# A change to a kernel

A Trainium2 kernel in raw Bass. Each change is traced through the code before it is run; then its result is given, and at the end why.

## The inputs

The reference program's inputs, by name, type and shape:

~~~text
L0_attn_x: float32 [4, 1024, 256]
L0_attn_norm1_w: float32 [256]
L0_attn_Wx: float32 [256, 256]
L0_attn_Wy: float32 [256, 256]
L0_attn_conv_w: float32 [4, 256]
L0_attn_conv_b: float32 [256]
L0_attn_Wi: float32 [256, 256]
L0_attn_Wa: float32 [256, 256]
L0_attn_lam: float32 [256]
L0_attn_Wo: float32 [256, 256]
L0_attn_norm2_w: float32 [256]
L0_attn_Wg: float32 [256, 1024]
L0_attn_Wu: float32 [256, 1024]
L0_attn_Wd: float32 [1024, 256]
L0_ffn_W1: float32 [256, 1024]
L0_ffn_b1: float32 [1024]
L0_ffn_W2: float32 [1024, 256]
L0_ffn_b2: float32 [256]
~~~

## The kernel

This version passes the check below. Parts that the changes do not touch are left out, as marked.

~~~python
from contextlib import ExitStack
import concourse.bass as bass
from concourse import mybir
FP32 = mybir.dt.float32
FP32R = mybir.dt.float32r
ACT = mybir.ActivationFunctionType
ALU = mybir.AluOpType
P = 128
T = 512
TT = T // P
TAPS = 4
LOOKBACK = TAPS - 1
RMS_EPS = 1e-6
LN_EPS = 1e-5
C_CONST = 8.0
GATE_FLOOR = 1e-12
SLOTS = 2
LAG_UP = 11
FROM = 14
DMA = 16
BLOCK = 32
def griffin_mlp_kernel(nc, x, norm1_w, Wx, Wy, conv_w, conv_b, Wi, Wa, lam, Wo, norm2_w, Wg, Wu, Wd,
                       W1, b1, W2, b2, out):
    B, S, D = x.shape
    H = Wg.shape[1]
    KD = D // P
    KH = H // P
    PAIRS = TT // 2
    CHUNKS = B * S // T
    UNITS = CHUNKS * KH
    assert S == 2 * T and KD == 2 and 2 * D == T and KH == 8
    x_dram = x.rearrange("b s d -> (b s) d").rearrange("(c t p) d -> c p t d", t=TT, p=P)
    out_dram = out.rearrange("b s d -> (b s) d").rearrange("(c t p) d -> c p t d", t=2, p=P)
    ctx = ExitStack()
    with ctx:
        def sb(name, shape, dt=FP32):
            return ctx.enter_context(nc.sbuf_tensor(name, shape, dt))
        def sem(name):
            return ctx.enter_context(nc.semaphore(name))
        dram = {"x": Wx, "y": Wy, "a": Wa, "i": Wi, "o": Wo, "g": Wg, "u": Wu, "d": Wd, "1": W1, "2": W2}
        w_hi, w_lo = {}, {}
        for n, w in dram.items():
            w_hi[n] = sb(f"w_{n}_hi", [P, w.shape[0] // P, w.shape[1]], FP32R)
            w_lo[n] = sb(f"w_{n}_lo", [P, w.shape[0] // P, w.shape[1]], FP32R)
        WIDTH = KD * H
        raw_of = {}
        with nc.sbuf_tensor("first_tT", [P, 2, KD, T], FP32) as raw:
            first_tT = [raw[:, c, :, :] for c in range(2)]
        with nc.sbuf_tensor("t_blocks", [P, KD, T], FP32) as t_blocks, nc.sbuf_tensor("t_raw", [P, KD, T], FP32) as t_raw:
            pass
        tT_hi = sb("tT_hi", [P, KD, T], FP32R)
        tT_lo = sb("tT_lo", [P, KD, T], FP32R)
        with nc.sbuf_tensor("u_blocks", [P, KD, T], FP32) as u_blocks, nc.sbuf_tensor("u_raw", [P, KD, T], FP32) as u_raw:
            pass
        mT_hi = sb("mT_hi", [P, KD, T], FP32R)
        mT_lo = sb("mT_lo", [P, KD, T], FP32R)
        with nc.sbuf_tensor("raw_xyai", [P, 4, KD * D], FP32) as raw:
            for at, n in enumerate("xyai"):
                raw_of[n] = raw[:, at, :]
        x1T_hi = sb("x1T_hi", [P, KD, T], FP32R)
        x1T_lo = sb("x1T_lo", [P, KD, T], FP32R)
        uT_hi = sb("uT_hi", [P, KD, T], FP32R)
        uT_lo = sb("uT_lo", [P, KD, T], FP32R)
        xs = [sb(f"xs{i}", [P, TT, D]) for i in range(2)]
        h1 = [sb("h1_0", [P, TT, D])]
        with nc.sbuf_tensor("raw_o", [P, KD * D], FP32) as raw:
            raw_of["o"] = raw[:, :]
        h1.append(sb("h1_1", [P, TT, D]))
        rows = [sb("row0", [P, TT, D])]
        with nc.sbuf_tensor("raw_1", [P, H], FP32) as raw:
            raw_1 = [raw[:, :]]
        rows.append(sb("row1", [P, TT, D]))
        normed = sb("normed", [P, TT, D])
        xb = sb("xb", [P, KD, T])
        decay = sb("decay", [P, KD, T])
        inp = sb("inp", [P, KD, T])
        gy = sb("gy", [P, KD, T])
        sb("units_gap", [P, 24])
        with nc.sbuf_tensor("raw_gud", [P, 3, WIDTH], FP32) as raw:
            for at, n in enumerate("gud"):
                raw_of[n] = raw[:, at, :]
            raw_1.append(raw[:, 1, H:2 * H])
            raw_of["2"] = raw[:, 2, :]
        gu_raw = sb("gu_raw", [P, SLOTS, T])
# ... lines 85 to 92 stand in the diff
        vecs = sb("vecs", [P, NV])
        ident = sb("ident", [P, P])
        b2_rows = sb("b2_rows", [P, D])
        minus_half = sb("minus_half", [P, TT])
        ln_eps = sb("ln_eps", [P, 1])
        rms_eps = sb("rms_eps", [P, 1])
        half_c = sb("half_c", [P, KD])
        sp = sb("sp", [P, 5, KD])
        ss1 = sb("ss1", [P, TT])
        ss2 = sb("ss2", [P, TT])
        rstd1 = sb("rstd1", [P, TT])
        rstd2 = sb("rstd2", [P, TT])
        ln_stats = [sb(f"ln_stats{i}", [P, TT, 6]) for i in range(2)]
        ln_mv = [sb(f"ln_mv{i}", [P, TT, 2]) for i in range(2)]
        ln_rstd = [sb(f"ln_rstd{i}", [P, TT]) for i in range(2)]
        xv = sb("xv", [P, KD, LOOKBACK + T])
        xtail = sb("xtail", [P, KD, LOOKBACK])
        h_last = sb("h_last", [P, KD])
        psum = [ctx.enter_context(nc.psum_tensor(f"psum{i}", [P, T], FP32)) for i in range(8)]
        GATE, UP, DOWN, SECOND, MIX = 0, 1, 2, 4, 6
        lams = vecs[:, VECS["lam"]:VECS["lam"] + KD]
        above, e, z, s, poly = (sp[:, i, :] for i in range(5))
        series = (1.0, 0.33333157340931463, 0.2001245514372712, 0.13980301338895737, 0.14089167624969626)
        LAM_STEPS = 8
        def vec(name, m):
            return vecs[:, VECS[name] + m:VECS[name] + m + 1]
        pieces = {"x": 2, "y": 2, "a": 1, "i": 1, "o": 1, "g": 2, "u": 2, "d": 2, "1": 2, "2": 2}
        def piece(ap, n, k):
            width = KD * dram[n].shape[1] * (dram[n].shape[0] // D) // pieces[n]
            return ap[:, k * width:(k + 1) * width]
        def raw_piece(n, k):
            return raw_1[k] if n == "1" else piece(raw_of[n], n, k)
        def flat(tensor):
            return tensor[:, :, :].rearrange("p k n -> p (k n)")
        def pair_of(tile, q):
            return tile[:, 2 * q:2 * q + 2, :].rearrange("p t d -> p (t d)")
        PACED = 2 * FROM - LAG_UP
        ASIDE = (1, 3, 5, 9, 11, 13)
        def second_units(r):
            if r < FROM:
                return ()
            if r < PACED:
                return (2 * (r - FROM), 2 * (r - FROM) + 1)
            return (r - LAG_UP,)
        def gate_bank(r):
            if r < PACED:
                return psum[SECOND] if r in ASIDE else psum[GATE]
            return psum[(r + 1) % 2]
        def up_bank(r):
            if r < PACED:
                return psum[SECOND + 1] if r in ASIDE else psum[UP]
            return psum[r % 2]
        def mlp_bank(w):
            return psum[w % 2]
        def x_squares(c):
            return c + 2
        def u_tiles(c):
            return TT * c + 1
        def h1_squares(c):
            return c + 2 + min(c, 1)
        def first_span(h):
            return slice(h * (T // 2 - LOOKBACK), (h + 1) * (T // 2))
        def first_x_bank(m, h, reach=0):
            at = h * LOOKBACK - reach
            return psum[2 * m + h][:, at:at + T // 2]
        def half(q):
            return slice(q * (T // 2), (q + 1) * (T // 2))
        def pair_bank(bank, q):
            return psum[bank + q][:, :].rearrange("p (f t) -> p f t", f=KD)
        def taps_done(c, step, m):
            return m * LOOKBACK + step + 1 if c == 0 else 6 * c + step * KD + m + 1
        BLOCKWISE = 3
        GROUPS = P // BLOCK
        def in_order(ap):
            return ap.rearrange("p (i t s) -> p t i s", i=GROUPS, t=TT)
        def by_token(ap):
            return ap.rearrange("p (t i s) -> p t i s", i=GROUPS, t=TT)
        def blocks_at(ap, rows, cols):
            return ap.rearrange("p (k g a) -> p k g a", k=KD, g=GROUPS)[rows * BLOCK:(rows + 1) * BLOCK, :, cols, :]
        def move_block(queue, src, dst, moved, i, j):
# ... lines 173 to 265 left out
        uT_hi_ready = sem("uT_hi_ready")
        uT_lo_ready = sem("uT_lo_ready")
# ... lines 268 to 274 left out
        s1_ready = sem("s1_ready")
# ... lines 276 to 305 left out
        def _(sync):
# ... lines 307 to 324 left out
            def move_t(c):
                sync.wait_ge(t_blocks_ready, KD * (c - BLOCKWISE + 1))
# ... lines 327 to 332 left out
            def move_e(c):
                sync.wait_ge(e_blocks_ready, KD * (c + 1))
                sync.wait_ge(s1_ready, 2 * (c + 2))
# ... lines 336 to 341 left out
            def move_u(c):
                sync.wait_ge(u_blocks_ready, KD * (c - BLOCKWISE + 1))
# ... lines 344 to 362 left out
            for c in range(2, CHUNKS):
# ... lines 364 to 374 left out
                if c >= BLOCKWISE:
# ... lines 376 to 395 left out
        def _(pe):
# ... lines 397 to 458 left out
                for h in range(2):
                    for m in range(KD):
                        if m == 0 and h == 1:
                            pe.wait_ge(vecs_ready, 1)
                        cols = first_span(h)
                        for k in range(KD):
                            if m == 0:
                                pe.wait_ge(first_tT_ready[h], k + 1)
                            last = nc.tensor.matmul(psum[2 * m + h][:, 0:cols.stop - cols.start],
                                                    raw_weight("x")[:, k, m * P:(m + 1) * P],
                                                    first_tT[0][:, k, cols], start=(k == 0), stop=(k == KD - 1))
                        last.then_inc(half_wx_done if h == 0 else wx_done, 1)
            def second_x(m, k):
                pe.wait_ge(second_tT_ready[k], 1)
                if k == 0:
                    pe.wait_ge(tanh_i_ready, KD)
                last = raw_step(psum[MIX + m][:, :], "x", m, k, first_tT[1])
                if k == KD - 1:
                    last.then_inc(wx_done, 1)
            def half_step(bank, n, k, h, moving):
                for m in range(KD):
                    last = nc.tensor.matmul(pair_bank(bank, h)[:, m, :], raw_weight(n)[:, k, m * P:(m + 1) * P],
                                            moving[:, k, half(h)], start=(k == 0 and m == 0), stop=(k == KD - 1),
                                            skip_group_check=True)
                return last
            def first_gates(h):
                pe.wait_ge(w_loaded["a"], DMA)
                pe.wait_ge(w_loaded["i"], DMA)
                steps = [("a", 0), ("i", 0), ("a", 1), ("i", 1)] if h == 0 else [("a", 0), ("a", 1), ("i", 0), ("i", 1)]
                for n, k in steps:
                    pe.wait_ge(half_taps_added if h == 0 else taps_added, taps_done(0, LOOKBACK - 1, k))
                    last = half_step(SECOND if n == "a" else MIX, n, k, h, xb)
                    if k == KD - 1:
                        last.then_inc(wa_done if n == "a" else wi_done, 1)
            def first_y(h):
                for k in range(KD):
                    last = half_step(DOWN, "y", k, h, first_tT[0])
                last.then_inc(wy_done, 1)
            def first_out(q):
                pe.wait_ge(tanh_a_ready, q + 1)
                pe.wait_ge(hy_ready, q + 1)
                for k in range(KD):
                    for tt in (2 * q, 2 * q + 1):
                        last = nc.tensor.matmul(half_bank(SECOND, tt), gy[:, k, toks(tt)], raw_weight("o")[:, k, :],
                                                start=k == 0 and tt % 2 == 0, stop=k == KD - 1,
                                                skip_group_check=True)
                last.then_inc(wo_done, 1)
            def mix_x(c, ms=range(KD)):
                pe.wait_ge(tT_lo_ready, 2 * (c - 2) + 2)
                for m in ms:
                    if c != BLOCKWISE:
                        pe.wait_ge(h1_ready, 2 * (c - 1) + m + 1)
                    product(psum[MIX + m][:, :], "x", m, tT_hi, tT_lo).then_inc(wx_done, 1)
            def mix_decay(c, bank=MIX):
                pe.wait_ge(xb_lo_ready, 2 * (c - 1) + 2)
                for m in range(KD):
                    product(psum[bank + m][:, :], "a", m, mT_hi, mT_lo).then_inc(wa_done, 1)
            def mix_input(c, bank=MIX):
                for m in range(KD):
                    if bank == MIX:
                        pe.wait_ge(tanh_a_ready, 2 * c + m + 1)
                    product(psum[bank + m][:, :], "i", m, mT_hi, mT_lo).then_inc(wi_done, 1)
            def mix_y(c, bank=MIX):
                for m in range(KD):
                    if bank == MIX:
                        pe.wait_ge(tanh_i_ready, 2 * c + m + 1)
                    product(psum[bank + m][:, :], "y", m, tT_hi, tT_lo).then_inc(wy_done, 1)
            def mix_out(c, bank=MIX, qs=range(PAIRS)):
                pe.wait_ge(hy_lo_ready, 2 * (c - 1) + 2)
                for tt in range(2 * qs[0], 2 * qs[-1] + 2):
                    for k in range(KD):
                        last = product_by_tokens(half_bank(bank, tt), "o", k, mT_hi[:, k, toks(tt)],
                                                 mT_lo[:, k, toks(tt)], k == 0 and tt % 2 == 0, k == KD - 1)
                    if tt % 2:
                        last.then_inc(wo_done, 1)
            def transpose_u(c):
                pe.wait_ge(u_ready, u_tiles(c))
                transposed(normed, uT_done)
            def first_transpose_x1():
                pe.wait_ge(x1_ready, TT)
# ... lines 539 to 555 stand in the diff
                elif r > PACED:
                    pe.wait_ge(gu_ready, r)
                elif r >= 2:
                    pe.wait_ge(gelu_ready, r if r in (KH - 1, KH) or r > FROM else r - 1)
                    if r > FROM:
# ... lines 561 to 567 stand in the diff
                last.then_inc(gate_done, 1)
            def up(r):
                m = r % KH
                if r == 0:
                    split_done("u")
                if r > PACED:
                    pe.wait_ge(gelu_ready, r)
                    pe.wait_ge(hid_hi_ready, r - LAG_UP)
                elif r >= 2:
                    pe.wait_ge(gu_ready, r if r in (KH - 1, KH) or r > FROM else r - 1)
                    if r > FROM:
                        pe.wait_ge(hid_hi_ready, 2 * (r - FROM))
                product(up_bank(r)[:, :], "u", m, uT_hi, uT_lo).then_inc(up_done, 1)
            def down(r):
                c, m = divmod(r, KH)
                pe.wait_ge(gu_lo_ready, r + 1)
                if r == 0:
                    pe.wait_ge(gy_ready, 2 * KD)
                elif m == 0:
                    pe.wait_ge(s1_ready, 2 * c)
                for tt in range(TT):
                    last = product_by_tokens(half_bank(DOWN, tt), "d", m, gu_hi[:, r % SLOTS, toks(tt)],
                                             gu_lo[:, r % SLOTS, toks(tt)], m == 0 and tt % 2 == 0, m == KH - 1)
                last.then_inc(d_done, 1)
            def step_up(i):
                q, m = divmod(i, KH)
                if m == 0:
                    pe.wait_ge(x1T_lo_ready, 2 * LAST + q + 1)
                if i < 2:
                    pe.wait_ge(hid_hi_ready, UNITS - KH - 1 + i)
                elif i == 3:
                    pe.wait_ge(x1T_lo_ready, 2 * LAST + 2)
                elif i >= 4:
                    pe.wait_ge(step_hi_ready, i - 3)
                cols = slice(m * P, (m + 1) * P)
                for k in range(KD):
                    nc.tensor.matmul(step_bank(i), w_hi["1"][:, k, cols], x1T_hi[:, k, half(q)], start=(k == 0),
                                     stop=False)
                    nc.tensor.matmul(step_bank(i), w_hi["1"][:, k, cols], x1T_lo[:, k, half(q)], start=False,
                                     stop=False)
                    last = nc.tensor.matmul(step_bank(i), w_lo["1"][:, k, cols], x1T_hi[:, k, half(q)], start=False,
                                            stop=(k == KD - 1))
                last.then_inc(step_w1_done, 1)
            def step_tile(i, tt):
                m = i % KH
                at = step_cols(i).start + tt % 2 * P
                first = m == 0 and tt in (0, TT - 1)
                return product_by_tokens(last_sum(tt), "2", m, hid_hi[:, i % SLOTS, at:at + P],
                                         hid_lo[:, i % SLOTS, at:at + P], first, m == KH - 1)
            def step_down(i):
                pe.wait_ge(step_lo_ready, i + 1)
                if i == 0:
                    pe.wait_ge(s1_ready, 2 * CHUNKS)
                if i == KH:
                    pe.wait_ge(s2_ready, 2 * LAST)
                for tt in (0, 1) if i < KH else (2, 3):
                    last = step_tile(i, tt)
                last.then_inc(step_e_done, 1)
            def last_second():
                for w in range(UNITS - LAG_UP, UNITS - KH):
                    mlp_up(w)
                    mlp_down(w - 1)
                for q in range(PAIRS):
                    pe.wait_ge(x1_ready, TT * LAST + 2 * q + 2)
                    for tt in (2 * q, 2 * q + 1):
                        for f in range(KD):
                            last = nc.tensor.transpose(pair_bank(MIX, q)[:, f, (tt % 2) * P:(tt % 2 + 1) * P],
                                                       rows[LAST % 2][:, tt, f * P:(f + 1) * P], ident[:, :])
                    last.then_inc(x1T_done, 1)
                mlp_down(UNITS - KH - 1)
                for i in range(STEPS - 2):
                    step_up(i)
                    if i == 2:
                        pe.wait_ge(b2_added, TT * LAST + 1)
                        pe.wait_ge(s1_ready, 2 * CHUNKS)
                        nc.tensor.matmul(last_sum(2), ident[:, :], rows[LAST % 2][:, 2, :], start=True, stop=False,
                                         skip_group_check=True)
                    if i >= 2:
                        step_down(i - 2)
                step_up(STEPS - 2)
# ... lines 648 to 794 left out
        def _(act):
# ... lines 796 to 855 left out
            def split_t_hi(c):
                act.wait_ge(t_blocks_moved, OFF_MOVES * (c - BLOCKWISE + 1))
                act.wait_ge(t_diagonal_placed, GROUPS * (c - BLOCKWISE + 1))
# ... lines 859 to 861 left out
            def move_u(c):
                act.wait_ge(u_blocks_ready, KD * (c - BLOCKWISE + 1))
                for i, j in OFF_DIAGONAL[:ACT_MOVES]:
                    move_block(act, flat(u_blocks), flat(u_raw), u_blocks_moved, i, j)
            def split_last_u_hi():
                for f in range(KD):
                    act.wait_ge(uT_done, 2 * BLOCKWISE + f + 1)
                    nc.scalar.activation(uT_hi[:, f, :], psum[MIX + f][:, :], ACT.Copy).then_inc(uT_hi_ready, 1)
            def split_u_hi(c):
                act.wait_ge(up_done, KH * c)
                act.wait_ge(u_blocks_moved, OFF_MOVES * (c - BLOCKWISE + 1))
                act.wait_ge(u_diagonal_placed, GROUPS * (c - BLOCKWISE + 1))
                for f in range(KD):
                    nc.scalar.activation(uT_hi[:, f, :], u_raw[:, f, :], ACT.Copy).then_inc(uT_hi_ready, 1)
# ... lines 876 to 892 left out
            def conv_start(c, m):
# ... lines 894 to 896 left out
                if c >= BLOCKWISE:
# ... lines 898 to 937 left out
            def gelu_y(c, bank=MIX):
# ... lines 939 to 944 left out
                for m in range(KD):
                    act.wait_ge(wy_done, 2 * c + m + 1)
                    dst, projected = gy[:, m, :], psum[bank + m][:, :]
                    if c >= BLOCKWISE:
# ... lines 949 to 974 left out
            def gelu_gate(r):
# ... lines 976 to 979 left out
                if KH * BLOCKWISE <= r < KH * LAST:
# ... lines 981 to 1027 left out
            def first_period(r):
# ... lines 1029 to 1060 left out
                if r == 7:
# ... lines 1062 to 1065 left out
                    split_hi_by_pairs(uT_hi, n, SECOND, uT_done, uT_hi_ready)
            def round_of(r):
# ... lines 1068 to 1109 left out
                for w in second_units(r):
                    relu(w)
                    if w == 2:
                        split_hi(uT_hi, uT_done, uT_hi_ready, n)
# ... lines 1114 to 1177 left out
            split_hi_by_pairs(uT_hi, 0, GATE, uT_done, uT_hi_ready)
# ... lines 1179 to 1199 left out
        def _(dve):
# ... lines 1201 to 1218 left out
            def split_u_lo(c):
                for f in range(KD):
                    dve.wait_ge(uT_hi_ready, 2 * c + f + 1)
                    transposes = u_raw[:, f, :] if c < LAST else psum[MIX + f][:, :]
                    nc.vector.tensor_tensor(uT_lo[:, f, :], transposes, uT_hi[:, f, :].bitcast(FP32),
                                            ALU.subtract).then_inc(uT_lo_ready, 1)
            def transpose_x1_blocks(c):
                if c + 1 < BLOCKWISE:
                    dve.wait_ge(uT_done, 2 * (c + 2))
                elif c + 1 == LAST:
                    dve.wait_ge(uT_done, 2 * BLOCKWISE + 2)
                else:
                    dve.wait_ge(u_blocks_ready, KD * (c + 2 - BLOCKWISE))
# ... lines 1232 to 1361 left out
            def statistics(c, i, q, sum_ready):
                row = rows[c % 2]
                dve.wait_ge(sum_ready, 2 * c + q + 1)
                if c >= 1:
                    dve.wait_ge(ve_done[i], 2 * c)
                for tt in (2 * q, 2 * q + 1):
                    nc.vector.bn_stats(ln_stats[i][:, tt, :], row[:, tt, :]).then_inc(bn_done[i], 1)
                for tt in (2 * q, 2 * q + 1):
                    dve.wait_ge(bn_done[i], 4 * c + tt + 1)
                    last = nc.vector.bn_aggr(ln_mv[i][:, tt, :], ln_stats[i][:, tt, :])
                last.then_inc(mv_done[i], 1)
# ... lines 1373 to 1384 left out
            def first_sum(c):
# ... lines 1386 to 1392 left out
                for q in range(PAIRS):
                    nc.vector.tensor_tensor(pair_of(rows[c % 2], q), psum[DOWN + q][:, :], pair_of(h1[c % 2], q),
                                            ALU.add).then_inc(s1_ready, 1)
# ... lines 1396 to 1413 left out
            def gate_times_up(r):
# ... lines 1415 to 1417 left out
                if KH * BLOCKWISE <= r < KH * LAST:
# ... lines 1419 to 1468 left out
            def first_period(r):
# ... lines 1470 to 1511 left out
                if r == 7:
# ... lines 1513 to 1515 left out
                    split_lo_by_pairs(uT_lo, uT_hi, 1, SECOND, uT_hi_ready, uT_lo_ready)
            def round_of(r):
                p, m = divmod(r, KH)
                n, f, s = p + 1, p - 1, p - 2
                mixing, first, second = n < CHUNKS, 0 <= f < CHUNKS, 0 <= s < CHUNKS
                if r == KH + 4 or m == 1 and f >= 1 and first:
                    normalise(f, 0, 0, x1_ready)
                    normalise(f, 0, 1, x1_ready)
                if r == KH + 4:
                    weight_lo("2", ks=[1])
                if r == FROM:
                    split_lo(x1T_lo, x1T_hi, x1T_hi_ready, x1T_lo_ready, f)
                if first and by_blocks(f):
                    if m == 1:
                        transpose_x1_blocks(f)
                    if m == 3 and not mixing:
                        split_x1_lo(f)
                if m == 4 and second:
                    transpose_e_blocks(s)
                if m == 5 and mixing and p == 1:
                    scan_both(n)
                if m == (7 if p == 1 else 6) and mixing:
                    for q in range(PAIRS):
                        add_mix(n, q)
                if m == 6 and second:
                    statistics(s, 1, 0, s2_ready)
                    statistics(s, 1, 1, s2_ready)
                if m == 5 and mixing and p >= 2:
                    hy_lo(n)
                if units(r):
                    gate_times_up(r)
                if m == 5 and p >= 2 and n < LAST:
                    transpose_blocks(n + 1)
                if m == 6 and p >= 2 and n < LAST:
                    transpose_u_blocks(n)
                if m == 7 and p >= 2 and n < LAST:
                    split_t_lo(n + 1)
                if m == 7 and n == LAST:
                    split_u_lo(n)
                if mixing:
                    if r == 2 * KH:
                        split_t_lo(n)
                    if r == KH:
                        convolve_half(n, 0, 0)
                    if r == KH + 1:
                        convolve_half(n, 1, 0)
                    if m == 1 and p >= 2:
                        convolve(n, 0)
                    if m == 2:
                        xb_lo(n)
                    if m == 4:
                        gated_input(n)
                    if m == 5 and p == 1:
                        gated(n)
                    if r == FROM:
                        hy_lo(n)
                if units(r):
                    gate_lo(r)
                if m == 5 and second:
                    second_sum(s)
                if m == 3 and mixing and first and by_blocks(f):
                    split_x1_lo(f)
                if m == 7 and mixing and p >= 2 and n < LAST:
                    split_u_lo(n)
                if m == 7 and second:
                    normalise(s, 1, 0, out_ready)
                    normalise(s, 1, 1, out_ready)
                if mixing:
                    if r == KH:
                        convolve_half(n, 0, 1)
                    if r == KH + 1:
                        convolve_half(n, 1, 1)
                        convolve(n, 2)
                    if m == 1 and p >= 2:
                        convolve(n, 1)
                        convolve(n, 2)
                    if m == 4:
                        room(n)
                        if p >= 2:
                            scan_both(n)
# ... lines 1596 to 1603 stand in the diff
                for w in second_units(r):
                    hidden_lo(w)
# ... lines 1606 to 1611 stand in the diff
                if r == KH + 3:
                    statistics(0, 0, 0, s1_ready)
                    statistics(0, 0, 1, s1_ready)
                    weight_lo("1", ks=[1])
                    weight_lo("2", ks=[0])
            steps = 0
            def lam_stepped(ins):
                nonlocal steps
                steps += 1
                ins.then_inc(lam_step, 1)
                dve.wait_ge(lam_step, steps)
            for q in range(PAIRS):
                first_norm_t(q)
            dve.wait_ge(vecs_ready, 1)
            dve.wait_ge(tT_done, 1)
            for f in range(KD):
                nc.vector.tensor_scalar(first_tT[0][:, f, half(0)], pair_bank(MIX, 0)[:, f, :], vec("n1", f), None,
                                        ALU.mult).then_inc(first_tT_ready[0], 1)
            dve.wait_ge(lam_exp, 1)
            lam_stepped(nc.vector.tensor_scalar(z, e, 2.0, None, ALU.add))
            lam_stepped(nc.vector.reciprocal(s, z))
            lam_stepped(nc.vector.tensor_tensor(s, s, e, ALU.mult))
            lam_stepped(nc.vector.tensor_tensor(z, s, s, ALU.mult))
            lam_stepped(nc.vector.tensor_scalar(poly, z, series[4], None, ALU.mult))
            lam_stepped(nc.vector.scalar_tensor_tensor(poly, poly, series[3], z, ALU.add, ALU.mult))
            for c in (2, 1):
                lam_stepped(nc.vector.scalar_tensor_tensor(poly, poly, series[c], z, ALU.add, ALU.mult))
            for h in range(2):
                for m in range(KD):
                    first_convolve(m, h)
            first_square(0)
            first_gated_input(0)
            first_square(1)
            dve.wait_ge(tT_done, 4)
            nc.vector.tensor_scalar(first_tT[1][:, 0, :], psum[GATE][:, :], vec("n1", 0), None,
                                    ALU.mult).then_inc(second_tT_ready[0], 1)
            first_gated_input(1)
            first_scan_input(0)
            for m in range(KD):
                first_scan(0, m)
            first_scan_input(1)
            first_gated(0)
            for m in range(KD):
                first_scan(1, m)
            first_gated(1)
            add_mix(0, 0, bank=SECOND)
            weight_lo("g", "n2", ks=[0])
            add_mix(0, 1, bank=SECOND)
            weight_lo("g", "n2", ks=[1])
            dve.wait_ge(h_ready, 2)
            for m in range(KD):
                nc.vector.tensor_copy(h_last[:, m:m + 1], xv[:, m, T - 1:T]).then_inc(h_saved, 1)
            dve.wait_ge(tT_done, 4)
            for tt in (0, 1, 3):
                dve.wait_ge(rms2_rstd, tt // 2 + 1)
                nc.vector.tensor_scalar(normed[:, tt, :], h1[0][:, tt, :], rstd2[:, tt:tt + 1], None,
                                        ALU.mult).then_inc(first_u_ready, 1)
            split_lo_by_pairs(uT_lo, uT_hi, 0, GATE, uT_hi_ready, uT_lo_ready)
            weight_lo("u", "n2")
            weight_lo("d", ks=[0])
            convolve_half(1, 0, 0)
            for r in range(KH):
                first_period(r)
            for r in range(KH, UNITS):
                round_of(r)
            dve.wait_ge(d_done, UNITS)
            dve.wait_ge(xh_ready, 2 * LAST)
            dve.wait_ge(out_stored[LAST % 2], LAST // 2 * PAIRS * DMA)
            for q in range(PAIRS):
                nc.vector.tensor_tensor(pair_of(rows[LAST % 2], q), psum[DOWN + q][:, :], pair_of(h1[LAST % 2], q),
                                        ALU.add).then_inc(s1_ready, 1)
                if q == 1:
                    hidden_lo(UNITS - LAG_UP)
                statistics(LAST, 0, q, s1_ready)
            normalise(LAST, 0, 0, x1_ready)
            hidden_lo(UNITS - LAG_UP + 1)
            normalise(LAST, 0, 1, x1_ready)
            hidden_lo(UNITS - LAG_UP + 2)
            for q in range(PAIRS):
                dve.wait_ge(x1T_hi_ready, 2 * LAST + q + 1)
                nc.vector.tensor_tensor(x1T_lo[:, :, half(q)], pair_bank(MIX, q),
                                        x1T_hi[:, :, half(q)].bitcast(FP32), ALU.subtract).then_inc(x1T_lo_ready, 1)
            for i in range(STEPS):
# ... lines 1695 to 1697 left out
                if i in (3, 4):
                    statistics(LAST - 1, 1, i - 3, s2_ready)
                if i in (5, 6):
                    normalise(LAST - 1, 1, i - 5, out_ready)
                if i == 10:
                    dve.wait_ge(step_e_done, KH)
                    dve.wait_ge(b2_added, TT * CHUNKS)
                    total = pair_of(rows[LAST % 2], 0)
                    nc.vector.tensor_tensor(total, psum[DOWN][:, :], total, ALU.add).then_inc(s2_ready, 1)
                if i == 11:
                    statistics(LAST, 1, 0, s2_ready)
                if i == 13:
                    normalise(LAST, 1, 0, out_ready)
            for tt in (2, 3):
                last_tile_statistics(tt)
            for tt in (2, 3):
                last_tile_norm(tt)
        @block.gpsimd
        def _(pool):
            def first_rms(c, ss, squared, ms_done, rstd, rstd_ready):
                for q in range(PAIRS):
                    tiles = slice(2 * q, 2 * q + 2)
                    pool.wait_ge(squared, 2 * c + q + 1)
                    nc.gpsimd.tensor_scalar(rstd[:, tiles], ss[:, tiles], 1.0 / D, RMS_EPS, ALU.mult,
                                            ALU.add).then_inc(ms_done, 1)
                    pool.wait_ge(ms_done, 2 * c + q + 1)
                    nc.gpsimd.tensor_tensor(rstd[:, tiles], rstd[:, tiles], minus_half[:, tiles],
                                            ALU.pow).then_inc(rstd_ready, 1)
            def rms(count, ss, squared, ms_done, rstd, rstd_ready):
                pool.wait_ge(squared, count)
                nc.gpsimd.tensor_scalar(rstd[:, :], ss[:, :], 1.0 / D, RMS_EPS, ALU.mult,
                                        ALU.add).then_inc(ms_done, 1)
                pool.wait_ge(ms_done, count)
                nc.gpsimd.tensor_tensor(rstd[:, :], rstd[:, :], minus_half[:, :], ALU.pow).then_inc(rstd_ready, 1)
            def norm_t(c):
                if c == 1:
                    pool.wait_ge(tT_done, 2)
                else:
                    pool.wait_ge(wy_done, 2 * c)
                pool.wait_ge(rms1_rstd, x_squares(c))
                for tt in range(TT):
                    dst = flat(t_raw)[:, tt * D:(tt + 1) * D] if c >= BLOCKWISE else normed[:, tt, :]
                    nc.gpsimd.tensor_scalar(dst, xs[c % 2][:, tt, :], rstd1[:, tt:tt + 1], 0.0,
                                            ALU.mult, ALU.add).then_inc(t_ready, 1)
            def head(c):
                if c >= 1:
                    pool.wait_ge(hy_ready, 2 * c)
                if c % 2 == 0:
                    nc.gpsimd.memset(xv[:, :, 0:LOOKBACK], 0.0).then_inc(xhead_ready, 1)
                else:
                    if c == 1:
                        pool.wait_ge(xraw_ready, 2)
                    else:
                        pool.wait_ge(xtail_saved, c - 1)
                    nc.gpsimd.tensor_copy(xv[:, :, 0:LOOKBACK], xtail[:, :, :]).then_inc(xhead_ready, 1)
            def tail(c):
                pool.wait_ge(xhead_ready, c + 1)
                pool.wait_ge(xraw_ready, 2 * c + 2)
                nc.gpsimd.tensor_copy(xtail[:, :, :], xv[:, :, T:T + LOOKBACK]).then_inc(xtail_saved, 1)
            def norm_u(c):
                rms(h1_squares(c), ss2, h1_squared, rms2_ms, rstd2, rms2_rstd)
                if c <= BLOCKWISE:
                    pool.wait_ge(uT_done, 2 * c)
                else:
                    pool.wait_ge(u_blocks_ready, KD * (c - BLOCKWISE))
                if by_blocks(c - 2):
                    pool.wait_ge(x1_blocks_moved, MOVES * (c - 2))
                if c >= 3:
                    pool.wait_ge(e_blocks_moved, MOVES * (c - 2))
                pool.wait_ge(rms2_rstd, h1_squares(c))
                for tt in range(TT):
                    nc.gpsimd.tensor_scalar(normed[:, tt, :], h1[c % 2][:, tt, :], rstd2[:, tt:tt + 1], 0.0,
                                            ALU.mult, ALU.add).then_inc(u_ready, 1)
            def place_u_diagonal(c):
                pool.wait_ge(u_blocks_ready, KD * (c - BLOCKWISE + 1))
                for i in range(GROUPS):
                    nc.gpsimd.tensor_copy(blocks_at(flat(u_raw), i, i),
                                          blocks_at(flat(u_blocks), i, i)).then_inc(u_diagonal_placed, 1)
                    pool.wait_ge(u_diagonal_placed, GROUPS * (c - BLOCKWISE) + i + 1)
            def place_t_diagonal(c):
                pool.wait_ge(t_blocks_ready, KD * (c - BLOCKWISE + 1))
                for i in range(GROUPS):
                    nc.gpsimd.tensor_copy(blocks_at(flat(t_raw), i, i),
                                          blocks_at(flat(t_blocks), i, i)).then_inc(t_diagonal_placed, 1)
# ... lines 1782 to 1788 stand in the diff
                    nc.gpsimd.tensor_tensor(total, total, pair_of(xs[c % 2], q), ALU.add).then_inc(xh_ready, 1)
            def ln_scale(c, i, q):
                pool.wait_ge(mv_done[i], 2 * c + q + 1)
                pair_rstd = ln_rstd[i][:, 2 * q:2 * q + 2]
                nc.gpsimd.tensor_scalar(pair_rstd, ln_mv[i][:, 2 * q:2 * q + 2, 1], 1.0, LN_EPS, ALU.mult,
                                        ALU.add).then_inc(ve_done[i], 1)
                pool.wait_ge(ve_done[i], 2 * c + q + 1)
                nc.gpsimd.tensor_tensor(pair_rstd, pair_rstd, minus_half[:, 0:2],
                                        ALU.pow).then_inc(ln_rstd_ready[i], 1)
            def add_b2(c):
                row = rows[c % 2]
                if by_blocks(c):
                    pool.wait_ge(x1_blocks_ready, KD * c)
                else:
                    pool.wait_ge(x1T_done, KD if c == 0 else 2 * KD)
                for tt in (2, 0, 1, 3) if c == LAST else range(TT):
                    nc.gpsimd.tensor_tensor(row[:, tt, :], row[:, tt, :], b2_rows[:, :],
                                            ALU.add).then_inc(b2_added, 1)
            def gate_hi(r):
                pool.wait_ge(gu_ready, r + 1)
                if r >= SLOTS:
                    pool.wait_ge(d_done, r - SLOTS + 1)
                nc.gpsimd.tensor_scalar(gu_hi[:, r % SLOTS, :], gu_raw[:, r % SLOTS, :], 1.0, 0.0, ALU.mult,
                                        ALU.add).then_inc(gu_hi_ready, 1)
            def round_of(r):
                p, m = divmod(r, KH)
                n, f, s = p + 1, p - 1, p - 2
                mixing, first, second = n < CHUNKS, 0 <= f < CHUNKS, 0 <= s < CHUNKS
                if p == 0:
                    gate_hi(r)
                    if r == 5:
                        rms(x_squares(2), ss1, x_squared, rms1_ms, rstd1, rms1_rstd)
                    if r == 7:
                        first_rms(n, ss2, h1_squared, rms2_ms, rstd2, rms2_rstd)
                        add_x_h1(n)
                    return
                if mixing:
                    if m == 0:
                        head(n)
                    if m == 1:
                        tail(n)
                if mixing and m == (7 if p == 1 else 6):
                    norm_u(n)
                if r < UNITS:
                    gate_hi(r)
                if (r == FROM or m == 5 and p >= 2) and n < LAST:
                    place_t_diagonal(n + 1)
                if m == 6 and p >= 2 and n < LAST:
                    place_u_diagonal(n)
                if (r == KH + 3 or m == 0 and f >= 1) and first:
                    for q in range(PAIRS):
                        ln_scale(f, 0, q)
                if m == 4 and p >= 2 and n + 1 < CHUNKS:
                    norm_t(n + 1)
                if m == 6 and second:
                    for q in range(PAIRS):
                        ln_scale(s, 1, q)
                if (r == FROM or m == 3 and f >= 1) and first:
                    add_b2(f)
                if mixing:
                    if n + 1 < CHUNKS:
                        if m == 2:
                            rms(x_squares(n + 1), ss1, x_squared, rms1_ms, rstd1, rms1_rstd)
                        if r == KH + 5:
                            norm_t(n + 1)
                    if m == 7:
                        add_x_h1(n)
            nc.gpsimd.memset(ident[:, :], 0.0).then_inc(ident_zero, 1)
            nc.gpsimd.memset(minus_half[:, :], -0.5)
            nc.gpsimd.memset(ln_eps[:, :], LN_EPS).then_inc(ln_eps_ready, 1)
            nc.gpsimd.memset(rms_eps[:, :], RMS_EPS).then_inc(rms_eps_ready, 1)
            pool.wait_ge(ident_zero, 1)
            nc.gpsimd.affine_select(out=ident[:, :], in_=ident[:, :], compare_op=ALU.not_equal, fill=1.0,
                                    base=0, pattern=[[-1, P]], channel_multiplier=1).then_inc(ident_ready, 1)
            head(0)
            pool.wait_ge(lam_exp, 1)
            nc.gpsimd.tensor_scalar(above, lams, 0.0, -0.5 * C_CONST, ALU.max, ALU.mult).then_inc(lam_last_steps, 1)
            pool.wait_ge(lam_step, LAM_STEPS)
            nc.gpsimd.tensor_scalar(poly, poly, -C_CONST, -C_CONST * series[0], ALU.mult,
                                    ALU.add).then_inc(lam_last_steps, 1)
# ... lines 1869 to 1909 left out
~~~

## The check

Each version is built for the chip and then run in the instruction-level simulator with its race detector on. The run must end, and the outputs must be finite and agree with the reference within bounds. A version can fail by a data race, a semaphore race, a deadlock, NaN or inf, wrong values, a read of memory that it has not written, or a refusal by the build. The simulator fills memory that was never written with NaN and refuses most reads of bytes that still belong to an earlier tile.

## Change 1, to the kernel above

~~~diff
--- before.py
+++ after.py
@@ -85,8 +85,10 @@
         gu_hi = sb("gu_hi", [P, SLOTS, T], FP32R)
         gu_lo = sb("gu_lo", [P, SLOTS, T], FP32R)
         hid_raw = sb("hid_raw", [P, SLOTS, T])
+        sb("hidden_gap", [P, 8])
         hid_hi = sb("hid_hi", [P, SLOTS, T], FP32R)
         hid_lo = sb("hid_lo", [P, SLOTS, T], FP32R)
+        sb("rows_gap", [P, 8])
         VECS = {"n1": 0, "cb": 2, "lam": 4, "n2": 6, "cw": 8, "b1": 16}
         NV = 16 + KH
         vec_rows = sb("vec_rows", [NV, P])
@@ -539,17 +541,18 @@
                 pe.wait_ge(gy_ready, 2 * 2 + 2)
                 transposed(rows[0], x1T_done)
             def high_half_first(dst, c):
+                by_pairs = c == 1
                 for k in range(KD):
-                    pe.wait_ge(uT_hi_ready, 2 * c + k + 1)
+                    pe.wait_ge(uT_hi_ready, 2 * c + (2 if by_pairs else k + 1))
                     nc.tensor.matmul(dst, w_hi["g"][:, k, 0:P], uT_hi[:, k, :], start=(k == 0), stop=False)
                     nc.tensor.matmul(dst, w_lo["g"][:, k, 0:P], uT_hi[:, k, :], start=False, stop=False)
                 for k in range(KD):
-                    pe.wait_ge(uT_lo_ready, 2 * c + k + 1)
+                    pe.wait_ge(uT_lo_ready, 2 * c + (2 if by_pairs else k + 1))
                     last = nc.tensor.matmul(dst, w_hi["g"][:, k, 0:P], uT_lo[:, k, :], start=False, stop=(k == KD - 1))
                 return last
             def gate(r):
                 c, m = divmod(r, KH)
-                if m == 0 and c < BLOCKWISE:
+                if r == 0:
                     pe.wait_ge(uT_lo_ready, 2 * c + 2)
                 if r == 1:
                     pe.wait_ge(h1_ready, 2)
@@ -561,7 +564,7 @@
                         pe.wait_ge(hid_hi_ready, 2 * (r - FROM) - 1)
                 if r == 0:
                     split_done("g")
-                if m == 0 and c >= BLOCKWISE:
+                if m == 0 and c >= 1:
                     last = high_half_first(gate_bank(r)[:, :], c)
                 else:
                     last = product(gate_bank(r)[:, :], "g", m, uT_hi, uT_lo)
@@ -1596,8 +1599,8 @@
                             gated(n)
                 if m == 0 and f >= 1 and first:
                     first_sum(f)
-                    statistics(f, 0, 0, s1_ready)
                     if r > PACED:
+                        statistics(f, 0, 0, s1_ready)
                         statistics(f, 0, 1, s1_ready)
                 if r == FROM:
                     transpose_blocks(n + 1)
@@ -1606,6 +1609,7 @@
                     if w == 2:
                         split_lo(uT_lo, uT_hi, uT_hi_ready, uT_lo_ready, n)
                     if w == 4:
+                        statistics(f, 0, 0, s1_ready)
                         statistics(f, 0, 1, s1_ready)
                 if r == KH + 2:
                     weight_lo("1", ks=[0])
@@ -1782,7 +1786,7 @@
                     pool.wait_ge(t_diagonal_placed, GROUPS * (c - BLOCKWISE) + i + 1)
             def add_x_h1(c):
                 pool.wait_ge(u_ready, u_tiles(c))
-                if c >= BLOCKWISE:
+                if c >= 2:
                     pool.wait_ge(uT_lo_ready, 2 * c + 2)
                 for q in range(PAIRS):
                     total = pair_of(h1[c % 2], q)
~~~

### Trace

1. The diff, in order.
 - Hunk 1 adds two [P, 8] FP32 gaps, one before `hid_hi` and one after `hid_lo`. SBUF addresses move.
 - Hunk 2 gives `high_half_first` a `by_pairs` wait for c == 1. The leading `uT_lo_ready` wait in `gate` is now for r == 0 only.
 - Hunk 3 takes the `high_half_first` path for c >= 1, so units 8 and 16 are new to it.
 - Hunks 4 and 5 move `statistics(f, 0, 0, s1_ready)` at r = 16 from after `first_sum` to w == 4. This touches `ln_stats[0]`, `ln_mv[0]`, `bn_done[0]` and `mv_done[0]`.
 - Hunk 6 makes `add_x_h1(2)` wait for `uT_lo_ready` >= 6.

2. Space, in bytes per partition, with KD=2, H=1024, D=256.
 - Weights: x, y, a, i, o are 2048 each for hi and lo, 20480 in all. g, u, d, 1, 2 are 8192 each for hi and lo, 81920 in all.
 - tT, mT, x1T, uT hi and lo: 32768. xs, h1, rows: 24576. normed: 4096. xb, decay, inp, gy: 16384.
 - Running sum: 180224. `units_gap` 96 and the six slot tensors 24576 give 204896.
 - Tail: vec_rows 512, vecs 96, ident 512, b2_rows 1024, small constants and sp 72, ss and rstd 64, ln 288, xv 4120, xtail 24, h_last 8, together 6720. Total 211616.
 - With 64 more it is 211680. The Trainium skill's SBUF page gives about 208 KiB usable. The margin is about 1,150 bytes. About a dozen small tensors rounded up to 32 bytes add a few hundred bytes, so it still fits.

3. Does the first gap break the raw overlay? `raw_gud` is 24576 bytes from the start of `gu_raw`. `hid_raw` stays at 12288..16384, which is `raw_1[1]`. `raw_of["2"]` stays at 16384..24576, with pieces split at 20480. `hid_hi` is now 16416..20512 and `hid_lo` 20512..24608. The staging area still ends before `vec_rows`, which begins higher than before.

4. What overlap is new? Slot 1 of `hid_hi` (18464..20512) now touches 32 bytes of piece 1 of "2". Could relu(1) write there before `weight_lo("2", ks=[1])` reads? That read is at r = KH + 4 = 12 on DVE. relu(1) belongs to r = 14 and takes the sum of the second MLP's up product, whose low moving half comes from `split_lo(x1T_lo, ...)` at r = FROM = 14 on the same DVE queue. The PE body of `mlp_up` is left out, but the product needs `x1T_lo`. The DVE queue is strict FIFO by the Trainium skill's engine pages, and the read lies two rounds before that split. `hid_lo` at 20512 is written by DVE in `hidden_lo`, at r >= 14, after its wait for `hid_hi_ready`, so behind that split too. Closed.

5. Unit 8 (c = 1). Is the pair wait right? Chunk 1 is split with `split_hi_by_pairs(uT_hi, n, SECOND, ...)` and `split_lo_by_pairs(uT_lo, uT_hi, 1, SECOND, ...)` at r == 7, so an increment covers one token half over both k. Waiting for one increment before k = 0 would read half-written columns. The new code waits for 2*1 + 2 = 4 for both k and for both hi and lo. Chunk 0 leaves each semaphore at 2, so 4 means both halves of chunk 1. That is exact.

6. Unit 16 (c = 2). The split is `split_hi(uT_hi, uT_done, uT_hi_ready, n)` at w == 2, which is r = 15, n = 2, with `split_lo` beside it. The values reach 5 and 6. The waits are 5 for k = 0 and 6 for k = 1, then 5 and 6 for lo. The helper bodies are left out; their non-pair form and `uT_done` counts of 2 per chunk match one increment per k, as `split_u_lo` prints for the later chunks. Nothing printed contradicts the waits.

7. Earlier starts into PSUM. Unit 8 writes `psum[GATE]`, bank 0, since 8 is not in ASIDE. Unit 7 used bank 0 too, and `gate(8)` waits `gelu_ready` >= 8, because r in (7, 8) selects r. The splits still running for chunk 1 read SECOND, banks 4 and 5. No bank is shared. Unit 9 goes to bank 4, but gate(8) has by then waited `uT_lo_ready` >= 4 for its last matmul, and PE queues gate(9) behind it.

8. Unit 16 also writes bank 0, since 16 < PACED = 17. The last occupant is the second MLP's unit 2, `mlp_bank(2)` = psum[0]. The wait is `hid_hi_ready` >= 2*2 - 1 = 3, so relu(2) is finished. gelu 15 is covered by `gelu_ready` >= 16. Chunk 2's u transposes are not shown to be in bank 0; the last chunk's printed code has them at MIX. The matmul group is opened once at k = 0 and closed by the last lo product, so the sum has all three products per k.

9. Does any later instruction lose the removed leading wait? `up(8)` and `up(16)` read `uT_lo` with no own wait. They follow gate on PE, whose last hi/lo waits reach 2c + 2, the same count as before. For r == 0 the old wait stays. For c >= 3 nothing changes.

10. Statistics at r = 16 (f = 1). 16 > 17 is false, so the first call moves; w == 4 is in `second_units(16)` = (4, 5), so both q run there once. At r = 24, r > PACED and both run after `first_sum`, as before. Order q 0 then 1 holds, so `bn_done[0]` waits 5..8 and `mv_done[0]` 3, 4 match. `ve_done[0]` >= 2 protects `ln_mv[0]` against Pool's reads in `ln_scale(0, 0, q)`.

11. Can that move deadlock? Its consumer is `ln_scale(1, 0, q)` on Pool at m == 0. `gate_hi(16)` is queued before it, so DVE's `gate_lo(16)` is served. Pool already had to wait for q = 1 at w == 4 before leaving that round, so blocking at q = 0 holds back nothing beyond the q = 0 scale. `rows[1]` is next changed by `normalise` at r = 17 and `add_b2(1)` at r = 19, both later. No cycle.

12. The added Pool wait: `add_x_h1(2)` is at r = 15, m == 7. It needs `uT_lo_ready` 6 from DVE at r = 15, w == 2. That needs the transposes, which need `u_ready` >= 9: `norm_u(2)` is earlier in the same Pool round. DVE's `gate_lo(15)` needs `gate_hi(15)`, also earlier. The hid path for w = 2 runs on PE, ACT and DVE. The next Pool item, `gate_hi(16)`, serves DVE round 16. `xh_ready` 4 is wanted by chunk 2's `first_sum` (r = 24) and by the reuse of xs[0]; the sync loop is left out, but its `range(2, CHUNKS)` puts chunk 3's `move_t` ahead of chunk 4. For c = 1 no wait is added, so unit 16's `first_sum(1)` is unaffected. No cycle on printed lines.

13. Weighing: the riskiest new access is unit 8 reading `uT_hi` before the low half is complete; `2 if by_pairs` closes it at value 4. The 32-byte overlap is closed through DVE order, and the bank 0 reuse by `gelu_ready` and `hid_hi_ready`. The remaining doubt is in the left-out helpers and sync queue. The forecast is a pass.

Verdict before the run: it passes the check (chance of passing: 86 in 100).

### Result

The version passed the check. It also gave the right result on a Trainium2 chip.

## Why change 1 passed

A near version failed with a data race:

~~~text
PsumBankConflict: PSUM bank conflict (core 0): PE WRITE(psum0) and the earlier DVE READ(psum0) both use PSUM bank 0, partitions 0-31, and nothing orders them: the earlier instruction is DVE instruction #53 and engine PE is only synchronized with DVE instructions through #52.
Prior Instruction I-5406 : DVE TensorTensor wait:S[uT_hi_ready]>=1 out=[dt.float32r@uT_lo_set:[[1024, 128], [512, 2], [1, 256]]] in=[dt.float32@psum0_set:[[512, 128], [1, 512]], dt.float32@uT_hi_set:[[1024, 128], [512, 2], [1, 256]]] op=AluOpType.subtract  update:S[uT_lo_ready]++1
[cut]
~~~

From that version to this one:

~~~diff
--- before.py
+++ after.py
@@ -542,5 +542,5 @@
                 transposed(rows[0], x1T_done)
             def high_half_first(dst, c):
-                by_pairs = c < 2
+                by_pairs = c == 1
                 for k in range(KD):
                     pe.wait_ge(uT_hi_ready, 2 * c + (2 if by_pairs else k + 1))
@@ -553,4 +553,6 @@
             def gate(r):
                 c, m = divmod(r, KH)
+                if r == 0:
+                    pe.wait_ge(uT_lo_ready, 2 * c + 2)
                 if r == 1:
                     pe.wait_ge(h1_ready, 2)
@@ -563,5 +565,5 @@
                 if r == 0:
                     split_done("g")
-                if m == 0:
+                if m == 0 and c >= 1:
                     last = high_half_first(gate_bank(r)[:, :], c)
                 else:
~~~

The place most likely to break is the first gate matmul of a chunk, now started before the DVE has subtracted the high half from the transposes in PSUM. For chunk 0 pair 0 of those transposes lies in the gate's own bank: `split_lo_by_pairs(uT_lo, uT_hi, 0, GATE, ...)` reads it from `psum[0]`, and `gate(0)` writes `psum[GATE]`. There `if r == 0:` with `pe.wait_ge(uT_lo_ready, 2 * c + 2)` holds the PE until both subtractions are done.

The near version lacked that wait and sent unit 0 through `high_half_first`, whose first matmuls wait only for `uT_hi_ready` 2. Its message names the PE write of psum0 against the DVE subtract with `wait:S[uT_hi_ready]>=1`, which is pair 0 of chunk 0.

Unit 8 may start early: chunk 1 is split from `SECOND`, banks 4 and 5, while 8 is not in `ASIDE` and writes bank 0. `by_pairs` makes it wait for 4, both token halves. Unit 16 writes bank 0 too. The bank of chunk 2's transposes is in left-out lines; likely it is another bank.

The rule is from the message and the Trainium skill's PSUM page: two engines on one bank and quadrant must be ordered.

The trace in hindsight. Steps 5 and 7 decided it: the value 4 for unit 8, and bank 0 against banks 4 and 5. Step 9 notes "For r == 0 the old wait stays" but does not say that chunk 0's splits read `GATE`, the hazard the near version met. Step 12 is false in "The next Pool item, `gate_hi(16)`": at r = 16, n = 3 is mixing and m is 0, so `head(3)` comes first and waits for `hy_ready` 6. This is harmless, as the pass shows. Step 8 rests on left-out lines for chunk 2's bank, step 6 for the split helpers, step 4 for `mlp_up`, step 12 for the sync queue. The pass settles these doubts for the simulated run.

To carry over. When a matmul is moved ahead of the wait for a low-half split, check for each chunk which PSUM bank that split still reads and whether the matmul writes the same bank, besides checking that its operands are ready.
